# A change to a kernel

A Trainium2 kernel in raw Bass. Each change is traced through the code before it is run; then its result is given, and at the end why.

## The inputs

The reference program's inputs, by name, type and shape:

~~~text
x: float32 [6250, 128]
src: int32 [200000]
dst: int32 [200000]
edge_type_200: int32 [200000]
L0_gnn_emb_rel: float32 [200, 128]
L0_gnn_loop_weight: float32 [128, 128]
L0_gnn_attn_fc_w: float32 [128, 384]
L0_gnn_attn_fc2_w: float32 [1, 128]
L1_gnn_rel_embed: float32 [200, 128]
L1_gnn_W_r1: float32 [128, 128]
L1_gnn_W_sl1: float32 [128, 128]
L1_gnn_W_el1: float32 [128, 128]
L1_gnn_W_r2: float32 [128, 128]
L1_gnn_W_sl2: float32 [128, 128]
L1_gnn_W_el2: float32 [128, 128]
~~~

## The kernel

This version passes the check below. Parts that the changes do not touch are left out, as marked.

~~~python
from contextlib import ExitStack, contextmanager
import concourse.bass as bass
from concourse import mybir
F32 = mybir.dt.float32
BF16 = mybir.dt.bfloat16
I32 = mybir.dt.int32
I16 = mybir.dt.int16
ALU = mybir.AluOpType
ACT = mybir.ActivationFunctionType
AX = mybir.AxisListType.X
P = 128
N, D, R, E = 6250, 128, 200, 200000
R2 = R - P
TN = 125
NT = N // TN
PAIRS = NT // 2
C = 34
HC = C // 2
WIN = C * P
GRAN = 32
EP = 125
EW = E // EP
NS = EW // GRAN
HW = 132
CUTS = ((0, 112), (112, EP))
G = 5
KG = N // G
TG = TN // G
GC = 2
GW = GC * P // GRAN
GB = 128
NGB = -(-KG // GB)
KGP = NGB * GB
HI = NT
CW = G * HI
JB = 5
BT = TG // JB
BCH = JB * GC
HGR = 32
NHG = KGP // HGR
HNODES = HGR * G
XP = 25
NXP = NT // XP
QB = 4
QK = 4
QW = WIN // (QB * QK)
RING = 17
BIG = 1e30
NBK = 4
RD = 5
HH = HI // 2
ND3 = 3 * D
SLOPE = (1.0 / 8.0 + 1.0 / 3.0) / 2.0
EPS = 1e-5
NBMAX = -(-E // WIN)
PADW = -(-(NBMAX * WIN) // P) - E // P + 1
PAD = P * PADW
NODST = 16383.0
GRP = 4
NG = -(-C // GRP)
TGRP = 8
NTG = -(-C // TGRP)
L0_LINKS = 37
assert EP * EW == E and NS * GRAN == EW and NT * TN == N and KG * G == N and TG * G == TN and BT * JB == TG
assert QB * QK * QW == WIN and QW % C == 0 and CW <= 256 and NXP * XP == NT and NBMAX * WIN <= E + PAD
SEQ = {}
for k_ in range(QK):
# ... lines 68 to 78 left out
    def __init__(self, eng, sem, passed):
        self.passed = passed
        self.eng, self.sem, self.base, self.count = eng, sem, 0, 0
    def link(self, ins):
        ins.then_inc(self.sem, 1)
        self.count += 1
        self.eng.wait_ge(self.sem, self.base + self.count)
    def link_alone(self, ins):
        self.link(ins)
        self.eng.nop().then_inc(self.passed, 1)
    @contextmanager
    def turns(self, turn, each, turns):
        outer = self.base + self.count
        self.base, self.count = outer + turn * each, 0
        yield
        assert self.count == each, (self.count, each)
        self.base, self.count = outer + turns * each, 0
def build(nc, x, src, dst, etype, emb_rel, loop_w, fc_w, fc2_w, rel_emb, W_r, W_sl, W_el, out):
    ctx = ExitStack()
    with ctx:
        def sb(name, shape, dt=F32):
            return ctx.enter_context(nc.sbuf_tensor(name, shape, dt))
        def sem(name):
            return ctx.enter_context(nc.semaphore(name))
        def dram(name, shape, dt):
            return nc.dram_tensor(name, shape, dt, kind="Internal").ap()
        d16, e16 = dram("dst16", (E,), I16), dram("etype16", (E,), I16)
        rec = dram("edge_records", (E // GRAN + 6, 2 * GRAN), F32)
        starts = dram("group_starts", (KGP + 8,), F32)
        drs = dram("edge_terms", (2, 3, WIN), F32)
        counts = dram("counts", (NT, P, HI * TN), BF16)
        rows0 = dram("rows0", (N, HW), F32)
        srcp, dstp, etp = (dram(n, (E + PAD,), I32) for n in ("src_padded", "dst_padded", "etype_padded"))
        table = [dram("rows_general", (N, HW), F32), dram("rows1", (N, D), F32), dram("rows2", (N, D), F32)]
        AW = 46460
        arena = sb("arena", [P, AW])
        at_ = [0]
        def here(word):
            at_[0] = word
        def carve(shape, dt=F32):
            n = 1
            for d_ in shape[1:]:
                n *= d_
            size = n
# ... lines 123 to 126 left out
            if dt != F32:
                v_ = v_.bitcast(dt)[:, 0:size]
            names = "abcd"[:len(shape) - 1]
            if len(names) > 1:
                v_ = v_.rearrange("p (%s) -> p %s" % (" ".join(names), " ".join(names)), **dict(zip(names[1:], shape[2:])))
            return v_
        y = carve([P, NT, D])
        CT = carve([P, 2, N], BF16)
# ... lines 135 to 139 left out
        dB = carve([P, WIN], I16)
        eB = carve([P, WIN], I16)
        tohT0 = carve([P, WIN], BF16)
        drow = carve([P, QK, QW])
        REC_AT = at_[0]
        AT = carve([P, HI, TN], BF16)
# ... lines 146 to 148 left out
        hotT, tohT1 = dB.bitcast(BF16), eB.bitcast(BF16)
# ... lines 150 to 154 left out
        dall = carve([P, EW], I32)
        srcl = carve([P, EW], I32)
        ET_AT = at_[0]
        etl = carve([P, EW], I32)
        d16s = carve([P, EW], I16)
        e16s = carve([P, EW], I16)
        ohh = carve([P, NS, NHG], BF16)
        olt = carve([P, NS, HGR + 2], BF16)
        vb = carve([P, ND3])
        smp = carve([P, 4, NS])
        pf = carve([P, HGR + 2])
# ... lines 166 to 177 left out
        qf = carve([P, EW])
        wfc = carve([P, ND3])
        embr = carve([P, 2, D])
        relr = carve([P, 2, D])
        relT = carve([P, R])
        assert at_[0] <= L0_AT + 8976
        here(L0_AT + 8976)
# ... lines 185 to 187 left out
        here(L0_AT + 8976)
        iota_i = carve([P, 256], I32)
        thr_i = carve([P, NT + 1], I32)
        pcol_i = carve([P, 1], I32)
# ... lines 192 to 196 left out
        here(L0_AT)
        hs = [carve([P, NT, ND3], BF16) for _ in range(2)]
        res = carve([P, NT, D])
        ring = carve([P, RD, HH, TN], BF16)
# ... lines 201 to 216 left out
        FS = sb("FS", [P, C])
        LS = sb("LS", [P, C])
# ... lines 219 to 224 left out
        M = sb("M", [P, C])
        z = sb("z", [P, C + 1])
        wexp = sb("wexp", [P, C + 1])
        rowd = sb("rowd", [1, 2, P])
        rowl = sb("rowl", [1, P])
        full = sb("full", [1, 2, P])
        XY = sb("XY", [1, 2, P])
        cfb = sb("cfb", [1, 2, P])
        cc = sb("cc", [P, 2])
        Zd = sb("Zd", [P, 2, 4], BF16)
        Zr = sb("Zr", [P, 2, 4], BF16)
        dpart = sb("dpart", [P, 4])
        fin = sb("fin", [P, 8])
        stat = sb("stat", [P, 6])
        tmp = sb("tmp", [P, 2, D])
        slt = sb("slt", [P, 2, D])
        iotab = sb("iotab", [P, 256], BF16)
        pcol = sb("pcol", [P, 2])
        thrp = sb("thrp", [P, NT])
        thr = sb("thr", [P, NT + 1])
        kcol = sb("kcol", [P, NGB])
        thr5 = sb("thr5", [P, HGR + 2])
        ident = sb("ident", [P, P])
        identb = sb("identb", [P, P], BF16)
        onesb = sb("onesb", [P, 1], BF16)
        ones = sb("ones", [P, P])
        epst = sb("epst", [P, 1])
        w2 = sb("w2", [P, 1])
        wall = sb("wall", [P, 2, ND3])
        wlp = sb("wlp", [P, D + 2])
        relW = sb("relW", [P, 2, 2, ND3], BF16)
        smp_i = smp[:, 3, :].bitcast(I32)
        dnx = sb("dnx", [P, 2], I32)
        vsum = sb("vsum", [P, 4])
        gst = sb("gst", [P, 3, NGB])
        gidx = sb("gidx", [P, NGB], I32)
        plan_i = sb("plan_i", [1, 64], I32)
        okf = sb("okf", [1, 8])
        ok_i = sb("ok_i", [1, 1], I32)
        agg2 = sb("agg2", [P, 2, D])
        endv = sb("endv", [1, 8])
        bank = [ctx.enter_context(nc.psum_tensor(f"bank{i}", [P, 512], F32)) for i in range(8)]
        S = {}
        spare = ("u_done th_ready th_ps cf_ready cf_ps z_ready w_ready wm acc_c fin pb ev oh hotT_ready hot_ready ct_done cte at_stored "
                 "dr_stored ld_dr dr_summed ld_wide self_used self_ps xT xTc relT_ps relT_c relW_ps relW_used deg_ps var recc_ready "
                 "recs_ready st_rec gath0 gath1 ld_w0 ld_w1 ld_xt0 ld_xt1 ld_xt2 x1_ready hT hTc nm h0 h1 r1 res_set hs_ready pd "
                 "sum_read half_done ring0 ring1 ring2 ring3 ring4 h_ready var2 rs2 o_ready").split()
        def s(name):
            if name not in S:
                S[name] = s(spare.pop()) if name.startswith("g_") else sem(name)
            return S[name]
        def seq(*key):
            return SEQ[key]
        def every(t, k):
            return t[k * XP:(k + 1) * XP]
        block = ctx.enter_context(nc.Block())
        def sp_shared(sp):
            for a, b in CUTS:
                sp.dma_start(dall[a:b], dst.rearrange("(p e) -> p e", p=EP)[a:b]).then_inc(s("ld_dst"), 16)
            sp.dma_start(dnx[0:EP - 1, 0:1], dst[EW:E].rearrange("(p e) -> p e", e=EW)[:, 0:1],
                         allow_slow_non_contiguous=True).then_inc(s("ld_dst"), 16)
            for k in range(NXP):
                for a, b in CUTS:
                    sp.dma_start(xin[a:b, k * XP:(k + 1) * XP, :], x.rearrange("(p t) f -> p t f", p=EP)[a:b, k * XP:(k + 1) * XP, :])\
                        .then_inc(s("ld_x%d" % k), 16)
            for a, b in CUTS:
                sp.dma_start(etl[a:b], etype.rearrange("(p e) -> p e", p=EP)[a:b]).then_inc(s("ld_et"), 16)
            for a, b in CUTS:
                sp.dma_start(srcl[a:b], src.rearrange("(p e) -> p e", p=EP)[a:b]).then_inc(s("ld_src"), 16)
# ... lines 294 to 297 left out
            sp.dma_start(tst[0:1, 0, 0:NT + 1], starts[0:KG + 1:TG].rearrange("(a t) -> a t", a=1),
                         allow_slow_non_contiguous=True).then_inc(s("ld_tst"), 16)
            for j in range(2):
                sp.dma_start(gst[:, j, :], starts[j:j + KGP].rearrange("(b p) -> p b", p=GB),
                             allow_slow_non_contiguous=True).then_inc(s("ld_gst"), 16)
            sp.wait_ge(s("d16_ready"), 1)
            for a, b in CUTS:
                sp.dma_start(d16.rearrange("(p e) -> p e", p=EP)[a:b], d16s[a:b]).then_inc(s("st_l16"), 16)
            sp.wait_ge(s("e16_ready"), 1)
            for a, b in CUTS:
                sp.dma_start(e16.rearrange("(p e) -> p e", p=EP)[a:b], e16s[a:b]).then_inc(s("st_l16"), 16)
            for k in range(NXP):
                sp.wait_ge(s("s_ready"), k + 1)
# ... lines 311 to 314 left out
        ROWS_STORED = 16 * 2 * NXP
        def sp_fast(sp):
            def load_lists(t):
                first = sp.value_load(plan_i[0:1, t:t + 1], min_val=0, max_val=E - WIN)
                if t >= 2:
                    sp.wait_ge(s("u_done"), t - 1)
                for a, w in ((src, srcw), (dst, dstw), (etype, etw)):
                    sp.dma_start(w[:, t % 2, :], a[bass.ds(first, WIN)].rearrange("(p c) -> p c", c=C)).then_inc(s("ld_w%d" % (t % 2)), 16)
                sp.dma_start(xt[0:TN, t % 3, :], x[t * TN:(t + 1) * TN]).then_inc(s("ld_xt%d" % (t % 3)), 16)
                return first
            def load_wide(t, first):
                if t >= 1:
                    sp.wait_ge(s("pb"), seq("dr", t - 1, QK - 1) + 1)
                for a, w in ((d16, dB), (e16, eB)):
                    sp.dma_start(w[:], a[bass.ds(first, WIN)].partition_broadcast(P)).then_inc(s("ld_wide"), 16)
            def reshape_terms(t):
                sp.wait_ge(s("ev"), seq("dr", t, QK - 1) + 1)
                for b in range(QB):
                    sp.dma_start(drs[t % 2, :, b * QK * QW:(b + 1) * QK * QW], drow[GRAN * b:GRAN * b + 3].rearrange("p k w -> p (k w)"))\
                        .then_inc(s("dr_stored"), 16)
                sp.wait_ge(s("dr_stored"), 16 * QB * (t + 1))
                if t >= 1:
                    sp.wait_ge(s("dr_summed"), t)
                sp.dma_start(drw[:], drs[t % 2].rearrange("j (p c) -> p j c", c=C)).then_inc(s("ld_dr"), 16)
# ... lines 339 to 371 left out
            for t in (NT - 2, NT - 1):
                sp.wait_ge(s("o_ready"), t + 1)
                sp.dma_start(out[t * TN:(t + 1) * TN], y[0:TN, t, :]).then_inc(s("out_stored"), 16)
            sp.wait_ge(s("out_stored"), 16 * NT)
        def pool_shared(pool):
            pool.iota(iota_i[:], [[1, 256]], base=0, channel_multiplier=0).then_inc(s("iotas"), 1)
            pool.iota(thr_i[:], [[TN, NT + 1]], base=0, channel_multiplier=0).then_inc(s("iotas"), 1)
            pool.iota(kcol_i[:], [[CW * GB, NGB]], base=0, channel_multiplier=CW).then_inc(s("iotas"), 1)
            pool.iota(pcol_i[:], [[0, 1]], base=0, channel_multiplier=1).then_inc(s("iotas"), 1)
            pool.memset(ident[:], 0.0).then_inc(s("pool_c"), 1)
            pool.memset(tri[:], 0.0).then_inc(s("pool_c"), 1)
            pool.wait_ge(s("pool_c"), 1)
            pool.affine_select(out=ident[:], in_=ident[:], compare_op=ALU.not_equal, fill=1.0, base=0,
                               pattern=[[-1, P]], channel_multiplier=1).then_inc(s("consts"), 1)
            pool.wait_ge(s("pool_c"), 2)
            pool.affine_select(out=tri[:], in_=tri[:], compare_op=ALU.is_ge, fill=1.0, base=0,
                               pattern=[[-1, P]], channel_multiplier=1).then_inc(s("tri_ready"), 1)
            pool.wait_ge(s("ld_dst"), 48)
            pool.tensor_copy(d16s[0:EP], dall[0:EP]).then_inc(s("d16_ready"), 1)
            pool.wait_ge(s("ld_et"), 32)
            pool.tensor_copy(e16s[0:EP], etl[0:EP]).then_inc(s("e16_ready"), 1)
        def pool_fast(pool):
            pool.wait_ge(s("st_rows"), ROWS_STORED)
            for t in range(NT):
                q = t % 2
                pool.wait_ge(s("ld_w%d" % q), 48 * (t // 2 + 1))
                if t == 1:
                    pool.wait_ge(s("st_rec"), 48)
                    pool.wait_ge(s("gi_ready"), 1)
                    for b in range(NGB):
                        pool.indirect_dma_start(
                            out=recw[:, b, :, :].rearrange("p a b -> p (a b)"), out_offset=None,
                            in_=rec.rearrange("(a j) r -> a j r", j=GW),
                            in_offset=bass.IndirectOffsetOnAxis(ap=gidx[:, b:b + 1], axis=1)).then_inc(s("ld_rec%d" % b), 16)
                if t >= 2:
                    pool.wait_ge(s("acc_c"), C * (t - 1))
                for c in range(C):
                    pool.indirect_dma_start(
                        out=rows[:, q, c, :], out_offset=None, in_=rows0,
                        in_offset=bass.IndirectOffsetOnAxis(ap=srcw[:, q, c:c + 1], axis=0)).then_inc(s("gath%d" % q), 16)
        def act_shared(act):
            for d_, s_ in ((w2[:], fc2_w.rearrange("a k -> k a")), (wfc[:], fc_w),
                           (embr[0:P, 0, :], emb_rel[0:P]), (embr[0:R2, 1, :], emb_rel[P:R]), (wlp[:, 0:D], loop_w)):
                act.dma_start(d_, s_).then_inc(s("ld_att"), 16)
            for d_, s_ in ((relr[0:P, 0, :], rel_emb[0:P]), (relr[0:R2, 1, :], rel_emb[P:R]),
                           (wall[:, 0, 0:D], W_el[0]), (wall[:, 0, D:2 * D], W_sl[0]), (wall[:, 0, 2 * D:ND3], W_r[0]),
                           (wall[:, 1, 0:D], W_el[1]), (wall[:, 1, D:2 * D], W_sl[1]), (wall[:, 1, 2 * D:ND3], W_r[1])):
                act.dma_start(d_, s_).then_inc(s("ld_wgt"), 16)
            for k in range(NXP):
                act.wait_ge(s("ld_x%d" % k), 32)
                act.activation(xs[0:EP, k * XP:(k + 1) * XP, 0:D], xin[0:EP, k * XP:(k + 1) * XP, :], ACT.Copy).then_inc(s("xs_copied"), 1)
        def act_evac(act, n, o, i):
            act.wait_ge(s("pb"), n + 1)
            act.activation(o, i, ACT.Copy).then_inc(s("ev"), 1)
        def act_fast(act):
            def terms(t):
                if t >= 1:
                    act.wait_ge(s("dr_stored"), 16 * QB * t)
                for k in range(QK):
                    n = seq("dr", t, k)
                    act_evac(act, n, drow[0:99, k, :], bank[4 + n % NBK][0:99, 0:QW])
            def types(t):
                act.wait_ge(s("ct_done"), t + 1)
                act.activation(CT[:, 0, t * TN:(t + 1) * TN], bank[3][:, 0:TN], ACT.Copy).then_inc(s("cte"), 1)
                act.activation(CT[0:R2, 1, t * TN:(t + 1) * TN], bank[3][0:R2, TN:2 * TN], ACT.Copy).then_inc(s("cte"), 1)
            def batch(t, j):
                if j == 0 and t >= 1:
                    act.wait_ge(s("at_stored"), 16 * t)
                for i in range(3):
                    n = seq("cnt", t, 3 * j + i)
                    w = 2 if i < 2 else 1
                    d0 = (j * JB + 2 * i) * G
                    act_evac(act, n, AT[:, :, d0:d0 + w * G], bank[4 + n % NBK][:, 0:w * CW].rearrange("p (d h) -> p h d", h=HI))
            def self_in(t):
                act.wait_ge(s("xT"), t + 1)
                act.activation(nT[:, 0, 0:TN], bank[1][:, 0:TN], ACT.Copy).then_inc(s("xTc"), 1)
            act.wait_ge(s("relT_ps"), 1)
            act.activation(relT[:], bank[2][:, 0:R], ACT.Copy).then_inc(s("relT_c"), 1)
            self_in(0)
            terms(0)
            types(0)
            for t in range(NT):
# ... lines 454 to 465 left out
                if t == 0:
                    types(1)
                    for b in range(NGB):
                        n = seq("idx", b)
                        act_evac(act, n, idx[:, :, b * GB:(b + 1) * GB], bank[4 + n % NBK][:, :].rearrange("p (m g) -> p m g", g=GB))
                    for j in range(BT):
                        batch(0, j)
# ... lines 473 to 483 left out
            def node_t(n):
                act.wait_ge(s("hT"), n + 1)
                act.activation(nT[:, n % 2, 0:TN], bank[n % 2][:, 0:TN], ACT.Copy).then_inc(s("hTc"), 1)
            def node_s(k, t):
                n = k * NT + t
                act.wait_ge(s("nm"), n + 1)
                act.activation(hs[k][0:TN, t, 0:D], bank[2 + n % 2][0:TN, 2 * D:ND3], ACT.Copy).then_inc(s("h0"), 1)
                if n >= 2:
                    act.wait_ge(s("res_set"), n - 1)
                act.activation(slt[0:TN, n % 2, :], bank[2 + n % 2][0:TN, D:2 * D], ACT.Copy, scale=niso[0:TN, t:t + 1]).then_inc(s("h0"), 1)
                act.wait_ge(s("r1"), n + 1)
                act.activation(hs[k][0:TN, t, D:2 * D], tmp[0:TN, n % 2, :], ACT.Copy).then_inc(s("h1"), 1)
# ... lines 496 to 506 left out
        def pe_shared(pe):
            pe.wait_ge(s("ld_att"), 16 * 5)
            pe.matmul(bank[0][:, 0:ND3], w2[:, 0:1].broadcast_to([P, P]), wfc[:], start=True, stop=True).then_inc(s("vb_ps"), 1)
            pe.matmul(bank[1][:, 0:1], wfc[:, D:2 * D], w2[:, 0:1], start=True, stop=True).then_inc(s("vd_ps"), 1)
            pe.wait_ge(s("hist_ready"), 1)
            for m in range(NS):
# ... lines 513 to 515 left out
            pe.wait_ge(s("pf_ready"), 1)
            pe.matmul(bank[2][0:NHG, 64:65], tri[0:NHG, 0:NHG], pf[0:NHG, HGR:HGR + 1], start=True, stop=True).then_inc(s("base_ps"), 1)
            pe.wait_ge(s("bad_ready"), 1)
            pe.matmul(bank[2][0:1, 128:130], ones[:, 0:1], vsum[:, 0:2], start=True, stop=True).then_inc(s("bad_ps"), 1)
        def pe_fast(pe):
            pe.wait_ge(s("consts"), 2)
            pe.wait_ge(s("ld_wgt"), 16 * 8)
            def self_in(t):
                pe.wait_ge(s("ld_xt%d" % (t % 3)), 16 * (t // 3 + 1))
                if t >= 1:
                    pe.wait_ge(s("self_used"), t)
                pe.transpose(bank[1][:, 0:TN], xt[0:TN, t % 3, :], ident[0:TN, 0:TN]).then_inc(s("xT"), 1)
            def self_out(t):
                pe.wait_ge(s("xTc"), t + 1)
                pe.matmul(bank[1][0:TN, P:P + D + 1], nT[:, 0, 0:TN], wlp[:, 0:D + 1], start=True, stop=True).then_inc(s("self_ps"), 1)
            def before(n):
                if n >= NBK:
                    pe.wait_ge(s("ev"), n - NBK + 1)
                return bank[4 + n % NBK]
            def terms(t):
                pe.wait_ge(s("hotT_ready"), t + 1)
                for k in range(QK):
                    n = seq("dr", t, k)
                    b_ = before(n)
                    for b in range(QB):
                        o = b_[GRAN * b:GRAN * b + 3, 0:QW]
                        cs = slice((b * QK + k) * QW, (b * QK + k + 1) * QW)
                        pe.matmul(o, Zd[0:TN, t % 2, 0:3], hotT[0:TN, cs], start=True, stop=False)
                        pe.matmul(o, Zr[:, 0, 0:3], tohT0[:, cs], start=False, stop=False)
                        r = pe.matmul(o, Zr[0:R2, 1, 0:3], tohT1[0:R2, cs], start=False, stop=True)
                    r.then_inc(s("pb"), 1)
            def types(t):
                pe.wait_ge(s("hot_ready"), t + 1)
                if t >= 1:
                    pe.wait_ge(s("cte"), 2 * t)
                for c in range(C):
                    pe.matmul(bank[3][:, 0:TN], toh[:, c, 0:P], hotb[:, c, 0:TN], start=(c == 0), stop=(c == C - 1))
                for c in range(C):
                    r = pe.matmul(bank[3][0:R2, TN:2 * TN], toh[:, c, P:R], hotb[:, c, 0:TN], start=(c == 0), stop=(c == C - 1))
                r.then_inc(s("ct_done"), 1)
            def degree(t):
                pe.wait_ge(s("cte"), 2 * t + 2)
                o = bank[3][0:TN, 2 * P + t:2 * P + t + 1]
                pe.matmul(o, CT[:, 0, t * TN:(t + 1) * TN], onesb[:, 0:1], start=True, stop=False)
                r = pe.matmul(o, CT[0:R2, 1, t * TN:(t + 1) * TN], onesb[0:R2, 0:1], start=False, stop=True)
                if t == NT - 1:
                    r.then_inc(s("deg_ps"), 1)
            def batch(t, j):
                pe.wait_ge(s("oh"), BT * t + j + 1)
                sl = (BT * t + j) % 2
                for i in range(3):
                    n = seq("cnt", t, 3 * j + i)
                    b_ = before(n)
                    for gi in range(2 * i, min(2 * i + 2, JB)):
                        for c in range(GC):
                            r = pe.matmul(b_[:, (gi - 2 * i) * CW:(gi - 2 * i + 1) * CW], ohl[:, sl, gi * GC + c, :], ohm[:, sl, gi * GC + c, :],
                                          start=(c == 0), stop=(c == GC - 1))
                    r.then_inc(s("pb"), 1)
            pe.transpose(bank[2][:, 0:P], relr[:, 0, :], ident[:])
            pe.transpose(bank[2][:, P:R], relr[0:R2, 1, :], ident[0:R2, 0:R2]).then_inc(s("relT_ps"), 1)
            self_in(0)
            self_out(0)
            pe.wait_ge(s("relT_c"), 1)
            for k in range(2):
                pe.matmul(bank[6 + k][:, 0:D], relT[:, 0:P], wall[:, k, 2 * D:ND3], start=True, stop=True)
                pe.matmul(bank[6 + k][0:R2, D:2 * D], relT[:, P:R], wall[:, k, 2 * D:ND3], start=True, stop=True).then_inc(s("relW_ps"), 1)
            pe.wait_ge(s("relW_used"), 1)
            terms(0)
            types(0)
            for t in range(NT):
                q = t % 2
                degree(t)
                if t + 1 < NT:
                    self_in(t + 1)
                pe.wait_ge(s("th_ready"), t + 1)
                pe.matmul(bank[0][0:1, 0:P], lf[:, C - 1:C], ident[:], start=True, stop=True)
                pe.matmul(bank[0][0:1, P:2 * P], lm_in[:, 0:1], ident[:], start=True, stop=True).then_inc(s("th_ps"), 1)
                if t + 1 < NT:
                    self_out(t + 1)
                pe.wait_ge(s("cf_ready"), t + 1)
                pe.matmul(bank[0][:, 2 * P:2 * P + 1], cfb[0:1, 0, :], ones[0:1, 0:1], start=True, stop=True)
                pe.matmul(bank[0][:, 2 * P + 1:2 * P + 2], cfb[0:1, 1, :], ones[0:1, 0:1], start=True, stop=True).then_inc(s("cf_ps"), 1)
                if t >= 1:
                    pe.wait_ge(s("fin"), t)
# ... lines 600 to 624 left out
            def node_t(n, i):
                pe.transpose(bank[n % 2][:, 0:TN], i, ident[0:TN, 0:TN]).then_inc(s("hT"), 1)
            def node_m(k, t):
                n = k * NT + t
                pe.wait_ge(s("hTc"), n + 1)
                if n >= 2:
                    pe.wait_ge(s("r1"), n - 1)
                    pe.wait_ge(s("h0"), 2 * (n - 1))
                pe.matmul(bank[2 + n % 2][0:TN, 0:ND3], nT[:, n % 2, 0:TN], wall[:, k, :], start=True, stop=True).then_inc(s("nm"), 1)
            def product(k, t, between=None):
                n = k * NT + t
                if n >= 2:
                    pe.wait_ge(s("sum_read"), n - 1)
                o = bank[4 + n % 2][0:TN, 0:ND3]
                for h in range(HI):
                    m = 2 * n + h // HH
# ... lines 641 to 649 left out
                pe.matmul(o, CT[:, 0, t * TN:(t + 1) * TN], relW[:, k, 0, :], start=False, stop=False)
                pe.matmul(o, CT[0:R2, 1, t * TN:(t + 1) * TN], relW[0:R2, k, 1, :], start=False, stop=True).then_inc(s("pd"), 1)
            for t in range(NT):
                pe.wait_ge(s("x1_ready"), t + 1)
# ... lines 654 to 658 left out
                def between(h):
                    if t >= 1 and h == 16:
                        pe.wait_ge(s("h_ready"), t)
                        node_t(NT + t - 1, agg2[0:TN, (t - 1) % 2, :])
                    if t >= 1 and h == 24:
                        node_m(1, t - 1)
                product(0, t, between)
            pe.wait_ge(s("h_ready"), NT)
            node_t(2 * NT - 1, agg2[0:TN, (NT - 1) % 2, :])
            node_m(1, NT - 1)
            for t in range(NT):
                product(1, t)
        def dve_shared(v, link):
            v.memset(ones[:], 1.0).then_inc(s("consts"), 1)
            v.memset(onesb[:], 1.0)
            v.memset(epst[:], EPS)
            v.memset(Kx[:], -BIG)
            v.memset(cfb[:], -BIG)
            v.memset(full[:], -BIG)
            v.memset(vsum[:], 0.0)
            v.memset(endv[:], float(E // GRAN))
            v.memset(agg2[:], -1000.0).then_inc(s("pad_ready"), 1)
            v.memset(viol[96:EP, EW - 1:EW], 0.0)
            v.memset(xs[:, :, D + 1:D + 2], 1.0)
            v.memset(xs[:, :, D + 2:HW], 0.0)
            for b in range(4, 8):
                v.memset(bank[b][:], 0.0)
            v.wait_ge(s("iotas"), 4)
            v.tensor_copy(iota[:], iota_i[:])
            v.tensor_copy(iotab[:], iota_i[:])
            v.tensor_copy(thr[:], thr_i[:])
            v.tensor_copy(kcol[:], kcol_i[:])
            v.tensor_scalar(thr5[:], iota_i[:, 0:HGR + 2], float(G), None, ALU.mult)
            link(v.tensor_copy(pcol[:, 0:1], pcol_i[:]))
            v.tensor_scalar(pcol[:, 1:2], pcol[:, 0:1], float(P), None, ALU.add)
            link(v.tensor_scalar(thrp[:], thr[:, 0:NT], pcol[:, 0:1], None, ALU.add))
            v.wait_ge(s("ld_dst"), 48)
            sm, qh, t0, t1 = (smp[0:EP, j, :] for j in range(4))
            link(v.tensor_copy(sm, dall[0:EP, 0:EW:GRAN]))
            link(v.tensor_scalar(qh, sm, 1.0 / HNODES, -0.496, ALU.mult, ALU.add))
            link(v.tensor_copy(smp_i[0:EP], qh))
            link(v.tensor_copy(qh, smp_i[0:EP]))
            link(v.scalar_tensor_tensor(t0, qh, -float(HNODES), sm, ALU.mult, ALU.add))
            link(v.tensor_scalar(t1, t0, 0.0, None, ALU.is_lt))
            link(v.tensor_tensor(qh, qh, t1, ALU.subtract))
            link(v.tensor_scalar(t1, t0, float(HNODES), None, ALU.is_ge))
            link(v.tensor_tensor(qh, qh, t1, ALU.add))
            link(v.scalar_tensor_tensor(t0, qh, -float(HNODES), sm, ALU.mult, ALU.add))
            v.tensor_tensor(ohh[0:EP], qh[:, :, None].broadcast_to([EP, NS, NHG]), iota[0:EP, None, 0:NHG].broadcast_to([EP, NS, NHG]),
                            ALU.is_equal)
            v.tensor_tensor(olt[0:EP, :, 0:HGR + 1], t0[:, :, None].broadcast_to([EP, NS, HGR + 1]),
                            thr5[0:EP, None, 0:HGR + 1].broadcast_to([EP, NS, HGR + 1]), ALU.is_lt).then_inc(s("hist_ready"), 1)
            v.tensor_tensor(viol[0:EP, 0:EW - 1], dall[0:EP, 0:EW - 1], dall[0:EP, 1:EW], ALU.is_gt)
            link(v.tensor_tensor(viol[0:EP - 1, EW - 1:EW], dall[0:EP - 1, EW - 1:EW], dnx[0:EP - 1, 0:1], ALU.is_gt))
            v.tensor_reduce(vsum[0:EP, 0:1], viol[0:EP, :], AX, ALU.add)
            v.wait_ge(s("vb_ps"), 1)
            link(v.tensor_copy(vb[:], bank[0][:, 0:ND3]))
            v.wait_ge(s("vd_ps"), 1)
            v.tensor_copy(wlp[:, D:D + 1], bank[1][:, 0:1])
            v.wait_ge(s("hist_ps"), 1)
            v.tensor_copy(pf[0:NHG, 0:HGR + 1], bank[2][0:NHG, 0:HGR + 1]).then_inc(s("pf_ready"), 1)
            def scores(k):
                v.wait_ge(s("ld_x%d" % k), 32)
                if k >= 1:
                    v.wait_ge(s("s_ready"), k)
                ts = slice(k * XP, (k + 1) * XP)
                link(v.tensor_tensor(prod[0:EP], xin[0:EP, ts, :], vb[0:EP, None, 0:D].broadcast_to([EP, XP, D]), ALU.mult))
                v.tensor_reduce(xs[0:EP, ts, D], prod[0:EP], AX, ALU.add).then_inc(s("s_ready"), 1)
            v.wait_ge(s("base_ps"), 1)
# ... lines 728 to 738 left out
            v.tensor_scalar(gst[:, 2, :], gst[:, 2, :], float(E // GRAN - GW), None, ALU.min)
            link(v.tensor_scalar(tws, tws, float((E - WIN) // GRAN), None, ALU.min))
            v.tensor_copy(gidx[:], gst[:, 2, :]).then_inc(s("gi_ready"), 1)
            v.tensor_scalar(plan_i[0:1, 0:NT], tws, float(GRAN), None, ALU.mult)
            v.tensor_tensor(gst[:, 1, :], gst[:, 1, :], gst[:, 2, :], ALU.subtract)
            link(v.tensor_tensor(tst[0:1, 2, 0:NT], tcnt[:, 1:NT + 1], tws, ALU.subtract))
            v.tensor_scalar(gst[:, 1, :], gst[:, 1, :], float(GW), None, ALU.is_gt)
            link(v.tensor_scalar(tst[0:1, 2, 0:NT], tst[0:1, 2, 0:NT], float(WIN // GRAN), None, ALU.is_gt))
            link(v.tensor_reduce(vsum[:, 1:2], gst[:, 1, :], AX, ALU.add))
            link(v.tensor_reduce(okf[0:1, 0:1], tst[0:1, 2, 0:NT], AX, ALU.add))
            v.nop().then_inc(s("bad_ready"), 1)
            v.wait_ge(s("bad_ps"), 1)
            link(v.tensor_reduce(okf[0:1, 1:2], bank[2][0:1, 128:130], AX, ALU.add))
            link(v.tensor_tensor(okf[0:1, 2:3], okf[0:1, 0:1], okf[0:1, 1:2], ALU.add))
            v.tensor_scalar(ok_i[:], okf[0:1, 2:3], 0.0, None, ALU.is_equal).then_inc(s("ok_ready"), 1)
        def dve_fast(v, link):
            for k in range(2):
                v.wait_ge(s("relW_ps"), k + 1)
                for h, n_ in ((0, P), (1, R2)):
                    w = bank[6 + k][0:n_, h * D:(h + 1) * D]
                    parts = [relW[0:n_, k, h, j * D:(j + 1) * D] for j in range(3)]
                    link(v.tensor_copy(parts[0], w))
                    link(v.tensor_tensor(tmp[0:n_, h, :], w, parts[0], ALU.subtract))
                    link(v.tensor_copy(parts[1], tmp[0:n_, h, :]))
                    link(v.tensor_tensor(parts[2], tmp[0:n_, h, :], parts[1], ALU.subtract))
            v.nop().then_inc(s("relW_used"), 1)
            v.wait_ge(s("consts"), 2)
            v.tensor_copy(identb[:], ident[:])
            def split(col, parts, n_):
                link(v.tensor_copy(parts[:, 0:1], col))
                link(v.tensor_tensor(dpart[0:n_, 0:1], col, parts[:, 0:1], ALU.subtract))
                link(v.tensor_copy(parts[:, 1:2], dpart[0:n_, 0:1]))
                return v.tensor_tensor(parts[:, 2:3], dpart[0:n_, 0:1], parts[:, 1:2], ALU.subtract)
            for h, n_ in ((0, P), (1, R2)):
                link(v.tensor_tensor(tmp[0:n_, h, :], embr[0:n_, h, :], vb[0:n_, 2 * D:ND3], ALU.mult))
                link(v.tensor_reduce(dpart[0:n_, 1:2], tmp[0:n_, h, :], AX, ALU.add))
                link(split(dpart[0:n_, 1:2], Zr[0:n_, h, 0:3], n_))
            def prepare_wide(t):
                v.wait_ge(s("self_ps"), t + 1)
                v.tensor_tensor(y[0:TN, t, :], xt[0:TN, t % 3, :], bank[1][0:TN, P:P + D], ALU.add)
                split(bank[1][0:TN, P + D:P + D + 1], Zd[0:TN, t % 2, 0:3], TN).then_inc(s("self_used"), 1)
                v.wait_ge(s("ld_wide"), 32 * (t + 1))
                link(v.tensor_scalar(rowd[:], dB[0:1, :].rearrange("a (p c) -> a c p", c=C)[:, 0:C:C - 1, :], -BIG, None, ALU.mult))
                v.tensor_tensor(rowl[0:1, 0:P - 1], rowd[0:1, 0, 1:P], rowd[0:1, 1, 0:P - 1], ALU.subtract)
                link(v.tensor_tensor(XY[0:1, 0, :], rowd[0:1, 1, :], rowd[0:1, 0, :], ALU.subtract))
                v.tensor_tensor(full[0:1, 0, 1:P], rowl[0:1, 0:P - 1], XY[0:1, 0, 1:P], ALU.add)
                link(v.tensor_tensor(full[0:1, 1, 0:P - 1], rowl[0:1, 0:P - 1], XY[0:1, 0, 0:P - 1], ALU.add))
                v.tensor_scalar(hotT[:], dB[:], thrp[:, t:t + 1], None, ALU.is_equal)
                v.tensor_scalar(tohT0[:], eB[:], pcol[:, 0:1], None, ALU.is_equal)
                v.tensor_scalar(tohT1[:], eB[:], pcol[:, 1:2], None, ALU.is_equal).then_inc(s("hotT_ready"), 1)
            def paired(hot_, col2, n_):
                w = hot_.shape[-1]
                shape = [P, n_, w // 2, 2]
                return v.tensor_tensor(hot_.rearrange("p c (j t) -> p c j t", t=2),
                                       iotab[:, 0:w].rearrange("p (j t) -> p j t", t=2)[:, None, :, :].broadcast_to(shape),
                                       col2[:, :, None, :].broadcast_to(shape), ALU.is_equal)
            def prepare_edges(t):
                q = t % 2
                v.wait_ge(s("ld_w%d" % q), 48 * (t // 2 + 1))
                v.tensor_scalar(dl2[:], dstw[:, q, :][:, :, None].broadcast_to([P, C, 2]), thr[:, t:t + 1], None, ALU.subtract)
                v.tensor_copy(et2[:], etw[:, q, :][:, :, None].broadcast_to([P, C, 2]))
                link(v.tensor_scalar(dstB[:], dstw[:, q, :], -BIG, None, ALU.mult))
                if t >= 1:
                    v.wait_ge(s("wm"), C * t)
                    v.wait_ge(s("ct_done"), t)
                paired(hotb, dl2, C)
                paired(toh, et2, C).then_inc(s("hot_ready"), 1)
                v.tensor_tensor(Kx[:, 1:C], dstB[:, 1:C], dstB[:, 0:C - 1], ALU.subtract)
                v.tensor_scalar(FS[:], dstB[:], dstB[:, 0:1], None, ALU.subtract)
                link(v.tensor_scalar(LS[:], dstB[:], dstB[:, C - 1:C], -1.0, ALU.subtract, ALU.mult))
            def terms(t):
                v.wait_ge(s("ld_dr"), 16 * (t + 1))
                link(v.tensor_tensor(dr[:], drw[:, 0, :], drw[:, 1, :], ALU.add))
                v.tensor_tensor(dr[:], dr[:], drw[:, 2, :], ALU.add).then_inc(s("dr_summed"), 1)
# ... lines 813 to 832 left out
            def finalize(t):
                a = bank[2]
                v.wait_ge(s("acc_c"), C * (t + 1))
                v.tensor_scalar(fin[0:TN, 1:2], a[0:TN, D + 1:D + 2], 0.5, None, ALU.is_lt)
                link(v.tensor_scalar(fin[0:TN, 0:1], a[0:TN, D + 1:D + 2], 0.5, None, ALU.max))
                link(v.reciprocal(fin[0:TN, 2:3], fin[0:TN, 0:1]))
                v.scalar_tensor_tensor(y[0:TN, t, :], a[0:TN, 0:D], fin[0:TN, 2:3], y[0:TN, t, :], ALU.mult, ALU.add).then_inc(s("fin"), 1)
                v.wait_ge(s("fin"), t + 1)
                link(v.scalar_tensor_tensor(y[0:TN, t, :], xt[0:TN, t % 3, :], fin[0:TN, 1:2], y[0:TN, t, :], ALU.mult, ALU.add))
                link(v.bn_stats(stat[0:TN, :], y[0:TN, t, :]))
                v.bn_aggr(mv[0:TN, t, :], stat[0:TN, :])
            def batch(t, j):
                n = BT * t + j
                if j == 0:
                    for kind in range(2):
                        r = v.tensor_copy(idx2[:, t % 2, kind, :].rearrange("p (g c t) -> p c g t", c=GC, t=2),
                                          idx[:, kind * GC:(kind + 1) * GC, t * TG:(t + 1) * TG][:, :, :, None].broadcast_to([P, GC, TG, 2]))
                    link(r)
                if n >= 2:
# ... lines 852 to 856 left out
            def records():
# ... lines 858 to 868 left out
                v.scalar_tensor_tensor(recs[0:EP, :, GRAN:2 * GRAN], a.rearrange("p (j r) -> p j r", r=GRAN), -float(TN),
                                       i_.rearrange("p (j r) -> p j r", r=GRAN), ALU.mult, ALU.add)
                v.scalar_tensor_tensor(recs[0:EP, :, 0:GRAN], dall[0:EP].rearrange("p (j r) -> p j r", r=GRAN), float(HI),
                                       a.rearrange("p (j r) -> p j r", r=GRAN), ALU.mult, ALU.add).then_inc(s("recs_ready"), 1)
            v.wait_ge(s("st_rows"), ROWS_STORED)
# ... lines 874 to 917 left out
            def node_in(k, t):
                n = k * NT + t
                b_ = bank[2 + n % 2]
                v.wait_ge(s("nm"), n + 1)
                v.wait_ge(s("h0"), 2 * n + 2)
                v.scalar_tensor_tensor(res[0:TN, t, :], b_[0:TN, 0:D], iso[0:TN, t:t + 1], slt[0:TN, n % 2, :], ALU.mult, ALU.add)\
                    .then_inc(s("res_set"), 1)
                if n >= 2:
                    v.wait_ge(s("hs_ready"), n - 1)
                v.tensor_tensor(tmp[0:TN, n % 2, :], b_[0:TN, 2 * D:ND3], hs[k][0:TN, t, 0:D], ALU.subtract).then_inc(s("r1"), 1)
            def node_out(k, t):
                n = k * NT + t
                v.wait_ge(s("h1"), n + 1)
                v.tensor_tensor(hs[k][0:TN, t, 2 * D:ND3], tmp[0:TN, n % 2, :], hs[k][0:TN, t, D:2 * D], ALU.subtract)\
                    .then_inc(s("hs_ready"), 1)
# ... lines 933 to 944 left out
            def gather_sum(k, t):
                n = k * NT + t
                o = agg2[0:TN, t % 2, :]
                v.wait_ge(s("pd"), n + 1)
                b_ = bank[4 + n % 2]
                if k == 0 and t >= 2:
                    v.wait_ge(s("hTc"), NT + t - 1)
                link(v.scalar_tensor_tensor(o, b_[0:TN, 0:D], norm[0:TN, t:t + 1], res[0:TN, t, :], ALU.mult, ALU.add))
                link(v.scalar_tensor_tensor(o, b_[0:TN, D:2 * D], norm[0:TN, t:t + 1], o, ALU.mult, ALU.add))
                v.scalar_tensor_tensor(o, b_[0:TN, 2 * D:ND3], norm[0:TN, t:t + 1], o, ALU.mult, ALU.add).then_inc(s("sum_read"), 1)
                v.wait_ge(s("sum_read"), n + 1)
                return v.scalar_tensor_tensor(o, o, SLOPE, o, ALU.mult, ALU.max)
# ... lines 957 to 963 left out
            def normalised(t):
                v.wait_ge(s("rs2"), t + 1)
                link(v.reciprocal(rstd[0:TN, t:t + 1], rstd[0:TN, t:t + 1]))
                v.tensor_scalar(y[0:TN, t, :], y[0:TN, t, :], mv[0:TN, t, 0:1], rstd[0:TN, t:t + 1], ALU.subtract, ALU.mult)\
                    .then_inc(s("o_ready"), 1)
# ... lines 969 to 1012 left out
        def g_tile(t_, i):
            return t_[:, bass.ds(i, 1), :].rearrange("p a f -> p (a f)")
        def sp_general(sp):
            sp.wait_ge(s("g_start"), 1)
            sp.dma_start(g_wfc[:], fc_w).then_inc(s("g_ld"), 16)
            sp.dma_start(g_emb[0:P, 0, :], emb_rel[0:P]).then_inc(s("g_ld"), 16)
            sp.dma_start(g_emb[0:R2, 1, :], emb_rel[P:R]).then_inc(s("g_ld"), 16)
            sp.dma_start(g_rel[0:P, 0, :], rel_emb[0:P]).then_inc(s("g_ld"), 16)
            sp.dma_start(g_rel[0:R2, 1, :], rel_emb[P:R]).then_inc(s("g_ld"), 16)
            sp.dma_start(g_wloop[:, 0:D], loop_w).then_inc(s("g_ld"), 16)
            sp.dma_start(g_xs[0:TN, :, 0:D], x.rearrange("(t p) f -> p t f", p=TN)).then_inc(s("g_ld"), 16)
# ... lines 1024 to 1031 left out
            def lists(b, *pairs):
                for a, w in pairs:
                    sp.dma_start(w[:, 0, :], a[bass.ds(b * WIN, WIN)].rearrange("(p c) -> p c", c=C)).then_inc(s("g_win"), 16)
            with sp.Fori(0, NT) as i:
                with sp.Fori(0, NBMAX) as b:
# ... lines 1037 to 1067 left out
        def act_general(act):
            def nodes(k):
                with act.Fori(0, NT) as i:
                    act.wait_ge(s("g_tp%d" % k), i + 1)
                    act.activation(nT[:, 0, :], bank[0][:, 0:P], ACT.Copy).then_inc(s("g_xt%d" % k), 1)
            nodes(0)
            with act.Fori(0, NT) as i:
                act.wait_ge(s("g_ct"), 1)
                act.sem_clear(s("g_ct"))
                act.activation(g_cT[:, 0, :], bank[5][:, 0:P], ACT.Copy)
                act.activation(g_cT[0:R2, 1, :], bank[5][0:R2, P:2 * P], ACT.Copy).then_inc(s("g_ctc"), 1)
                act.wait_ge(s("g_er"), 1)
                act.sem_clear(s("g_er"))
# ... lines 1081 to 1106 left out
        def pe_general(pe):
# ... lines 1108 to 1112 left out
            pe.transpose(bank[5][:, 0:P], g_emb[:, 0, :], ident[:])
            pe.transpose(bank[5][:, P:R], g_emb[0:R2, 1, :], ident[0:R2, 0:R2]).then_inc(s("g_v3"), 1)
            pe.wait_ge(s("g_vr"), 1)
            pe.matmul(bank[6][:, 0:R], g_vrb[:], g_embT[:], start=True, stop=True).then_inc(s("g_v3"), 1)
            def nodes(k, rhs, width):
                with pe.Fori(0, NT) as i:
                    pe.wait_ge(s("g_sg%d" % k), i + 1)
                    pe.transpose(bank[0][:, 0:P], slt[:, 0, :], ident[:]).then_inc(s("g_tp%d" % k), 1)
                    pe.wait_ge(s("g_xt%d" % k), i + 1)
                    pe.matmul(bank[1][:, 0:width], nT[:, 0, :], rhs, start=True, stop=True).then_inc(s("g_mp%d" % k), 1)
            nodes(0, g_wloop[:], D + 2)
            pe.wait_ge(s("g_low"), 1)
            pe.transpose(bank[4][0:1, 0:P], g_small[:, 0:1], ident[:]).then_inc(s("g_low_ps"), 1)
            pe.wait_ge(s("g_low"), 2)
            pe.matmul(bank[4][:, 256:257], ones[0:1, :], g_small[0:1, 2:3], start=True, stop=True).then_inc(s("g_low_ps"), 1)
            with pe.Fori(0, NT) as i:
                with pe.Fori(0, NBMAX) as b:
# ... lines 1130 to 1136 left out
                pe.transpose(bank[5][:, 0:P], g_cacc[:, 0:P], ident[:])
                pe.transpose(bank[5][0:R2, P:2 * P], g_cacc[:, P:R], ident[:]).then_inc(s("g_ct"), 1)
                pe.wait_ge(s("g_ctc"), 1)
                pe.sem_clear(s("g_ctc"))
                pe.matmul(bank[5][:, 2 * P:3 * P], g_rel[:, 0, :], g_cT[:, 0, :], start=True, stop=False)
                pe.matmul(bank[5][:, 2 * P:3 * P], g_rel[0:R2, 1, :], g_cT[0:R2, 1, :], start=False, stop=True).then_inc(s("g_er"), 1)
            with pe.Fori(0, NBMAX) as b:
                pe.wait_ge(s("g_up"), 1)
# ... lines 1145 to 1172 left out
            for k in (1, 2):
# ... lines 1174 to 1181 left out
                with pe.Fori(0, NT) as i:
# ... lines 1183 to 1186 left out
                    pe.sem_clear(s("g_fs"))
                    pe.matmul(bank[6][0:TN, 0:D], g_sT[:, 0:TN], wall[:, k - 1, 2 * D:ND3], start=True, stop=True).then_inc(s("g_fo"), 1)
        def dve_general(v):
            gc = [0]
            def link(ins):
                ins.then_inc(s("g_seq"), 1)
                gc[0] += 1
                v.wait_ge(s("g_seq"), gc[0])
            def turn_over(*names):
                for n_ in names:
                    v.sem_clear(s("g_" + n_))
                v.sem_clear(s("g_seq"))
                gc[0] = 0
            v.wait_ge(s("st_rows"), ROWS_STORED)
            v.wait_ge(s("xs_copied"), NXP)
            for n_, c_ in (("ld_wgt", 128), ("ld_att", 80), ("ld_src", 32), ("st_l16", 64)):
                v.wait_ge(s(n_), c_)
            v.memset(g_xs[96:P, :, :], 0.0)
            v.memset(g_up[:], 0.0)
# ... lines 1206 to 1311 left out
                    def max_of(o, top):
                        link(v.scalar_tensor_tensor(t0, top, low1, bt, ALU.add, ALU.add))
                        link(v.scalar_tensor_tensor(o, t0, 0.01, t0, ALU.mult, ALU.max))
# ... lines 1315 to 1354 left out
            def layer_norm(k):
                v.wait_ge(s("rs"), 2 if k == 0 else 3)
                if k == 0:
                    v.reciprocal(norm[0:TN], norm[0:TN])
                link(v.reciprocal(rstd[0:TN], rstd[0:TN]))
                turn_over()
                with v.Fori(0, NT) as i:
                    one = bass.ds(i, 1)
                    a = g_acc[0:TN, one, 0:D].rearrange("p a f -> p (a f)")
                    v.tensor_scalar(a, a, mv[0:TN, one, 0:1].rearrange("p a f -> p (a f)"), rstd[0:TN, one],
                                    ALU.subtract, ALU.mult).then_inc(s("g_ns1") if k == 0 else s("g_fin"), 1)
# ... lines 1366 to 1429 left out
        def _(sp):
            sp_shared(sp)
            sp.wait_ge(s("ok_ready"), 1)
            ok = sp.value_load(ok_i[0:1, 0:1], min_val=0, max_val=1)
            with sp.If(ok):
                sp_fast(sp)
            with sp.Else():
                sp_general(sp)
        @block.gpsimd
        def _(pool):
            pool_shared(pool)
            pool.wait_ge(s("ok_ready"), 1)
            ok = pool.value_load(ok_i[0:1, 0:1], min_val=0, max_val=1)
            with pool.If(ok):
                pool_fast(pool)
            with pool.Else():
                pool_general(pool)
        @block.scalar
        def _(act):
            act_shared(act)
            act.wait_ge(s("ok_ready"), 1)
            ok = act.value_load(ok_i[0:1, 0:1], min_val=0, max_val=1)
            with act.If(ok):
                act_fast(act)
            with act.Else():
                act_general(act)
        @block.tensor
        def _(pe):
            pe_shared(pe)
            pe.wait_ge(s("ok_ready"), 1)
            ok = pe.value_load(ok_i[0:1, 0:1], min_val=0, max_val=1)
            with pe.If(ok):
                pe_fast(pe)
            with pe.Else():
                pe_general(pe)
        @block.vector
        def _(v):
            ch = Chain(v, s("dve_seq"), s("dve_passed"))
            dve_shared(v, ch.link)
            v.wait_ge(s("ok_ready"), 1)
            ok = v.value_load(ok_i[0:1, 0:1], min_val=0, max_val=1)
            with v.If(ok):
                dve_fast(v, ch.link)
            with v.Else():
                dve_general(v)
_INS = ['x', 'src', 'dst', 'edge_type_200', 'L0_gnn_emb_rel', 'L0_gnn_loop_weight', 'L0_gnn_attn_fc_w', 'L0_gnn_attn_fc2_w',
        'L1_gnn_rel_embed', 'L1_gnn_W_r1', 'L1_gnn_W_sl1', 'L1_gnn_W_el1', 'L1_gnn_W_r2', 'L1_gnn_W_sl2', 'L1_gnn_W_el2']
def kernel(**inputs):
# ... lines 1478 to 1483 left out
    for name in _INS:
        v = _np.ascontiguousarray(inputs[name])
        arrays[f"in_{name}_dram"] = v
        a[name] = nc.dram_tensor(f"in_{name}_dram", v.shape, _mybir.dt.from_np(v.dtype), kind="ExternalInput").ap()
    out = nc.dram_tensor("out_0_dram", (N, D), F32, kind="ExternalOutput").ap()
# ... lines 1489 to 1495 left out
~~~

## The check

Each version is built for the chip and then run in the instruction-level simulator with its race detector on. The run must end, and the outputs must be finite and agree with the reference within bounds. A version can fail by a data race, a semaphore race, a deadlock, NaN or inf, wrong values, a read of memory that it has not written, or a refusal by the build. The simulator fills memory that was never written with NaN and refuses most reads of bytes that still belong to an earlier tile. The race detector takes semaphore waits and drains, with what follows from them, as order. Queue order serves between TensorE's matmuls and transposes, except in the row-tile case below; on another engine it does not order a compute instruction's write after an earlier compute instruction's read, whatever the distance. It also counts as data races, when nothing orders them, two engines on one PSUM bank and 32-partition quadrant, reads included; two matmuls from different row tiles of one tiling mode into one bank and quadrant; and two Pool instructions in which different Q7 cores both read or both write the same 16 partitions, the cores being counted from each operand's start partition. A wait on an engine's compute instruction covers its earlier compute instructions. Most reads of SBUF or PSUM bytes last written under another tensor's name are refused, padding included.

## Change 1, to the kernel above

~~~diff
--- before.py
+++ after.py
@@ -46,6 +46,7 @@
 QW = WIN // (QB * QK)
 RING = 17
 BIG = 1e30
+SHIFT = 128.0
 NBK = 4
 RD = 5
 HH = HI // 2
@@ -240,6 +241,7 @@
         slt = sb("slt", [P, 2, D])
         iotab = sb("iotab", [P, 256], BF16)
         pcol = sb("pcol", [P, 2])
+        thr2 = sb("thr2", [P, NT + 2, 2], I16)
         thrp = sb("thrp", [P, NT])
         thr = sb("thr", [P, NT + 1])
         kcol = sb("kcol", [P, NGB])
@@ -264,6 +266,10 @@
         agg2 = sb("agg2", [P, 2, D])
         endv = sb("endv", [1, 8])
         bank = [ctx.enter_context(nc.psum_tensor(f"bank{i}", [P, 512], F32)) for i in range(8)]
+        thrq_w = bank[1][:, 384:386 + NT]
+        thrq = thrq_w.bitcast(I16)
+        iotap_w = bank[0][:, 384:512]
+        iotap = iotap_w.bitcast(BF16)
         S = {}
         spare = ("u_done th_ready th_ps cf_ready cf_ps z_ready w_ready wm acc_c fin pb ev oh hotT_ready hot_ready ct_done cte at_stored "
                  "dr_stored ld_dr dr_summed ld_wide self_used self_ps xT xTc relT_ps relT_c relW_ps relW_used deg_ps var recc_ready "
@@ -387,9 +393,9 @@
             pool.affine_select(out=tri[:], in_=tri[:], compare_op=ALU.is_ge, fill=1.0, base=0,
                                pattern=[[-1, P]], channel_multiplier=1).then_inc(s("tri_ready"), 1)
             pool.wait_ge(s("ld_dst"), 48)
-            pool.tensor_copy(d16s[0:EP], dall[0:EP]).then_inc(s("d16_ready"), 1)
+            pool.tensor_scalar(d16s[0:EP], dall[0:EP], SHIFT, None, ALU.add).then_inc(s("d16_ready"), 1)
             pool.wait_ge(s("ld_et"), 32)
-            pool.tensor_copy(e16s[0:EP], etl[0:EP]).then_inc(s("e16_ready"), 1)
+            pool.tensor_scalar(e16s[0:EP], etl[0:EP], SHIFT, None, ALU.add).then_inc(s("e16_ready"), 1)
         def pool_fast(pool):
             pool.wait_ge(s("st_rows"), ROWS_STORED)
             for t in range(NT):
@@ -685,13 +691,17 @@
                 v.memset(bank[b][:], 0.0)
             v.wait_ge(s("iotas"), 4)
             v.tensor_copy(iota[:], iota_i[:])
-            v.tensor_copy(iotab[:], iota_i[:])
+            link(v.tensor_copy(iotab[:], iota_i[:]))
+            v.tensor_copy(iotap_w[:, 0:128], iotab[:, 0:256].bitcast(F32))
             v.tensor_copy(thr[:], thr_i[:])
             v.tensor_copy(kcol[:], kcol_i[:])
             v.tensor_scalar(thr5[:], iota_i[:, 0:HGR + 2], float(G), None, ALU.mult)
             link(v.tensor_copy(pcol[:, 0:1], pcol_i[:]))
             v.tensor_scalar(pcol[:, 1:2], pcol[:, 0:1], float(P), None, ALU.add)
             link(v.tensor_scalar(thrp[:], thr[:, 0:NT], pcol[:, 0:1], None, ALU.add))
+            v.tensor_scalar(thr2[:, 0:NT, :], thrp[:, :, None].broadcast_to([P, NT, 2]), SHIFT, None, ALU.add)
+            link(v.tensor_scalar(thr2[:, NT:NT + 2, :], pcol[:, :, None].broadcast_to([P, 2, 2]), SHIFT, None, ALU.add))
+            link(v.tensor_copy(thrq_w[:, 0:NT + 2], thr2[:].rearrange("p t k -> p (t k)").bitcast(F32)))
             v.wait_ge(s("ld_dst"), 48)
             sm, qh, t0, t1 = (smp[0:EP, j, :] for j in range(4))
             link(v.tensor_copy(sm, dall[0:EP, 0:EW:GRAN]))
@@ -773,6 +783,10 @@
                 link(v.tensor_tensor(tmp[0:n_, h, :], embr[0:n_, h, :], vb[0:n_, 2 * D:ND3], ALU.mult))
                 link(v.tensor_reduce(dpart[0:n_, 1:2], tmp[0:n_, h, :], AX, ALU.add))
                 link(split(dpart[0:n_, 1:2], Zr[0:n_, h, 0:3], n_))
+            def matches(out_, list_, two):
+                shape = [P, WIN // 2, 2]
+                return v.tensor_tensor(out_.rearrange("p (j t) -> p j t", t=2), list_.rearrange("p (j t) -> p j t", t=2),
+                                       two[:, None, :].broadcast_to(shape), ALU.is_equal)
             def prepare_wide(t):
                 v.wait_ge(s("self_ps"), t + 1)
                 v.tensor_tensor(y[0:TN, t, :], xt[0:TN, t % 3, :], bank[1][0:TN, P:P + D], ALU.add)
@@ -783,14 +797,14 @@
                 link(v.tensor_tensor(XY[0:1, 0, :], rowd[0:1, 1, :], rowd[0:1, 0, :], ALU.subtract))
                 v.tensor_tensor(full[0:1, 0, 1:P], rowl[0:1, 0:P - 1], XY[0:1, 0, 1:P], ALU.add)
                 link(v.tensor_tensor(full[0:1, 1, 0:P - 1], rowl[0:1, 0:P - 1], XY[0:1, 0, 0:P - 1], ALU.add))
-                v.tensor_scalar(hotT[:], dB[:], thrp[:, t:t + 1], None, ALU.is_equal)
-                v.tensor_scalar(tohT0[:], eB[:], pcol[:, 0:1], None, ALU.is_equal)
-                v.tensor_scalar(tohT1[:], eB[:], pcol[:, 1:2], None, ALU.is_equal).then_inc(s("hotT_ready"), 1)
+                matches(hotT, dB, thrq[:, 2 * t:2 * t + 2])
+                matches(tohT0, eB, thrq[:, 2 * NT:2 * NT + 2])
+                matches(tohT1, eB, thrq[:, 2 * NT + 2:2 * NT + 4]).then_inc(s("hotT_ready"), 1)
             def paired(hot_, col2, n_):
                 w = hot_.shape[-1]
                 shape = [P, n_, w // 2, 2]
                 return v.tensor_tensor(hot_.rearrange("p c (j t) -> p c j t", t=2),
-                                       iotab[:, 0:w].rearrange("p (j t) -> p j t", t=2)[:, None, :, :].broadcast_to(shape),
+                                       iotap[:, 0:w].rearrange("p (j t) -> p j t", t=2)[:, None, :, :].broadcast_to(shape),
                                        col2[:, :, None, :].broadcast_to(shape), ALU.is_equal)
             def prepare_edges(t):
                 q = t % 2
~~~

### Trace

1. The diff, in order:
- `SHIFT = 128.0`, a constant.
- `thr2`, a new SBUF tensor [P, 52, 2] of int16, 208 bytes per partition.
- `thrq_w` is bank 1, columns 384 to 435, with `thrq` its int16 view. `iotap_w` is bank 0, columns 384 to 511, with `iotap` its bf16 view of 256 elements.
- `pool_shared`: the copies into `d16s` and `e16s` become an add of 128. The semaphores `d16_ready` and `e16_ready` are unchanged.
- `dve_shared`: the `iotab` copy is linked, `iotap_w` is filled from `iotab`, `thr2` is filled from `thrp` and `pcol`, and `thrq_w` is filled from `thr2`.
- `dve_fast`: a new helper `matches` replaces three `tensor_scalar` compares in `prepare_wide`, reading `thrq` from bank 1.
- `paired` reads `iotap` from bank 0 in place of `iotab`.

2. Space. The addition is 208 bytes per partition and two views of existing PSUM banks. The growth is small and some allocations are left out, so no total is formed.

3. Shapes and views. `thr2[:]` flattened is 104 int16 elements, 208 bytes, or 52 fp32 words. `thrq_w[:, 0:NT + 2]` is 52 words, and 384 + 52 = 436, below 512. `iotab[:, 0:256].bitcast(F32)` is 128 words and `iotap_w` is 512 - 384 = 128 words. In `matches`, `WIN // 2` is 4352 / 2 = 2176 pairs. For t = 49 the slice is 98:100, then 100:102 and 102:104 for the two type columns. All are in bounds.

4. Do the copies through fp32 keep the bits? A pair (128, 128) of int16 is 0x00800080, whose fp32 exponent field is 1, so it is a normal number. The largest value is 49*125 + 127 + 128 = 6380, 0x18EC, also normal and far from NaN. For bf16 pairs (2j, 2j+1), the high half is the odd number, such as 0x3F80 for 1.0, so the word is normal. No subnormal or NaN arises, and the shift of 128 is what ensures that. The PSUM writes are of 4-byte dtype, which the Trainium skill's PSUM page requires of VectorE.

5. Operand rules. `matches` takes `dB` or `eB` from SBUF and one operand from PSUM; `paired` takes `iotap` from PSUM and `dl2` or `et2` from SBUF. One PSUM tensor input per VectorE instruction is allowed, at any dtype aligned to its element; the offset of `thrq[:, 2t]` is a multiple of 4 bytes.

6. Values. `d16` holds dst + 128 and `thrq` holds t*125 + p + 128, so equality is unchanged. `e16` holds type + 128 against pcol + 128 and pcol + 256. Int16 holds at most 6249 + 128 = 6377. `rowd` is made from `dB` times -BIG; its printed uses (`rowl`, `XY`) are differences of two such values, so the shift cancels up to rounding and equal nodes still give exactly zero. Any readers of `d16` in the general path would be in left-out lines and no claim is made on them.

7. Is the DVE fill ordered on its own engine? `link(v.tensor_copy(iotab[:], iota_i[:]))` makes the queue wait before `iotap_w` is read from `iotab`. `thrp` is linked before `thr2`. The second `thr2` write is linked, and a wait on an engine's compute instruction covers its earlier compute instructions, so the first half is covered too. `thrq_w` is linked as well. The chain on DVE is complete.

8. Who else touches bank 0 during that prologue? `pe_shared` opens with `pe.wait_ge(s("ld_att"), 16 * 5)` and then `pe.matmul(bank[0][:, 0:ND3], ...)`, which writes columns 0 to 383 on all 128 partitions, then `pe.matmul(bank[1][:, 0:1], ...)` on all 128 partitions. `ld_att` is incremented five times by 16, by the DMAs that ACT issues at the start of `act_shared`; those DMAs wait for nothing printed before them, being the first statement of that function.

9. What does DVE wait for before `v.tensor_copy(iotap_w[:, 0:128], ...)`? Only `v.wait_ge(s("iotas"), 4)` from Pool, plus its own link. Pool's iotas wait for nothing from TensorE. In the other direction, TensorE waits only on `ld_att`, and no DVE increment precedes those DMAs. DVE's first printed wait on TensorE is `v.wait_ge(s("vb_ps"), 1)`, which comes after the `ld_dst` wait and the whole histogram block, far below the new writes. So the bank 0 fill and the first matmul have no path between them either way.

10. Do disjoint columns help? The matmul covers columns 0 to 383 and the fill covers 384 to 511, so no byte overlaps. The Trainium skill's PSUM page says that two engines on the same bank and 32-partition quadrant collide even at disjoint columns, and the check counts that pair as a race. Both span all four quadrants. The same holds for the `thrq_w` write to bank 1 against the `vd_ps` matmul, which follows the same single wait.

11. Did the earlier code have this contact? There, DVE's prologue memsets touch `bank[b]` for b in 4 to 7 only, while `pe_shared`'s printed lines use banks 0, 1 and 2, and DVE reads bank 0 after `vb_ps`. The contact is new.

12. Fast path, bank 1. `prepare_wide(t)` increments `self_used` on the last instruction of `split`, before the three `matches` that read bank 1. TensorE's `self_in(t + 1)` waits only `self_used` at t + 1, the `ld_xt` load and program-order items, then transposes into bank 1. For t = 0, DVE may be in `matches` for tile 0. `terms(0)` waits `hotT_ready` before the loop, which orders that trip. ACT's `self_in` reads of bank 1 are another contact; the call sites of `prepare_wide` for later trips are left out, so this remains a further possible fault.

13. Fast path, bank 0. `paired` reads `iotap` in `prepare_edges(t)`, and probably in left-out `batch`, while TensorE writes `bank[0][0:1, 0:P]` after `th_ready` and `bank[0][:, 2 * P:2 * P + 1]` after `cf_ready`. Whether those waits cover each read depends on unseen lines. The prologue finding does not need it.

14. First matmuls and stored data: `start=True` clears written-bits of the bank, not its data, so `iotap` and `thrq` would survive later groups. Values are not the trouble.

15. Weighing. No build refusal and no wrong arithmetic appears in the printed lines. The fault met first is the unordered pair in the prologue: TensorE's `vb_ps` matmul into bank 0 against DVE's copy into `iotap_w`, with the like pair in bank 1. It holds on every run, since order is judged by semaphores rather than by timing. The forecast is a data race on a PSUM bank.

Verdict before the run: it fails with a data race (chance of passing: 3 in 100).

### Result

The version failed with a data race.

~~~text
PsumBankConflict: PSUM bank conflict (core 0): PE WRITE(bank0) and the earlier DVE WRITE(bank0) both use PSUM bank 0, partitions 0-31, and nothing orders them: the earlier instruction is DVE instruction #19 and engine PE is only synchronized with DVE instructions through #0.
Prior Instruction I-35295 : DVE TensorCopy wait:S[dve_seq]>=1 out=[dt.float32@bank0_set+384:[[512, 128], [1, 128]]] in=[dt.float32@iotab_set:[[128, 128], [1, 128]]] 
Current Instruction I-14739 :  PE Matmult wait:S[ld_att]>=80 out=[dt.float32@bank0_set:[[512, 128], [1, 384]]] in=[dt.float32@arena_set+20338:[[46460, 128], [1, 384]], dt.float32@w2_set:[[1, 128], [0, 128]]] start_tensor_calc=True stop_tensor_calc=True tile_size=(128, 128) tile_position=(0, 0)  update:S[vb_ps]++1
~~~

## Trying a fix

Steps 8 to 10 found this. DVE instruction #19 fills `iotap_w` (`bank0_set+384`); the `vb_ps` matmul, waiting only `ld_att` >= 80, knows DVE through #0. Moving the `hist_ready` wait above both matmuls covers that fill and `thrq_w`; DVE reaches it without TensorE.

~~~diff
--- before.py
+++ after.py
@@ -513,7 +513,7 @@
         def pe_shared(pe):
             pe.wait_ge(s("ld_att"), 16 * 5)
+            pe.wait_ge(s("hist_ready"), 1)
             pe.matmul(bank[0][:, 0:ND3], w2[:, 0:1].broadcast_to([P, P]), wfc[:], start=True, stop=True).then_inc(s("vb_ps"), 1)
             pe.matmul(bank[1][:, 0:1], wfc[:, D:2 * D], w2[:, 0:1], start=True, stop=True).then_inc(s("vd_ps"), 1)
-            pe.wait_ge(s("hist_ready"), 1)
             for m in range(NS):
                 r = pe.matmul(bank[2][0:NHG, 0:HGR + 1], ohh[0:EP, m, :], olt[0:EP, m, 0:HGR + 1], start=(m == 0), stop=(m == NS - 1))
~~~

Both prologue fills precede the `hist_ready` increment, and DVE waits `vb_ps` only after it, so no deadlock arises. In bank 1, `terms(t)` likely waits `hotT_ready` before `self_in(t + 1)`, covering `matches`. The remaining risk is `iotap` in `batch`, whose calls are left out: a read between `th_ready` and `th_ps`, or `cf_ready` and `cf_ps`, would collide in bank 0. A pass is somewhat more likely than not. Chance of passing: 60 in 100.

The patched version passed the check.

The run confirms that the moved `hist_ready` wait cures the race, though the version was not run on a chip. It orders more than needed: `hist_ready` also covers the histogram block, so both matmuls give up their freedom to overlap it; an increment right after the `thrq_w` fill, waited for in the same place, would order both pairs, though that was not run. The forecast on `terms(t)` and `batch` guessed at left-out calls, and `batch` was not the only remaining risk: the printed `prepare_edges` reads `iotap` through `paired`, and its call sites are left out too. The run reported no conflict, but which branch it took, fast or general, is not printed.

## Why change 1 failed

The rule, from the check and the Trainium skill's PSUM page, goes by bank and 32-partition quadrant, so disjoint columns need an order as much as shared ones. Before the change DVE first touched banks 0 and 1 after `vb_ps` and `vd_ps`, and those waits were the protection.

If the accesses overlap on a chip, the run would be harmed: that page gives `PSUM_COLLISION`, with VectorE writes colliding with TensorE mostly dropped. Whether they would overlap in time was not measured.

The trace in hindsight. The forecast before the first run was right. Steps 8 to 10 decided it, and step 11's contrast holds.

One figure is loose: step 6's int16 maximum of 6377 is that of `d16` alone, while `thr2`, also int16, reaches the 6380 of step 4; both fit, so nothing rests on it. Step 4 is loose in one clause: the shift of 128 keeps the int16 pairs from being subnormal, while the bf16 pairs take no shift and are normal through their odd high half.

The like pair in bank 1 was not reached by the message; the same missing wait makes it likely, and the moved wait covers it too. Steps 12 and 13 rested on left-out call sites. The patched version keeps both views where they were, and the check reported no conflict; that settles these steps only if the run took the fast path, which is not printed. For step 12, `self_used` is indeed raised before `matches` reads bank 1, but `terms(t)` waits for `hotT_ready`, which the last `matches` raises; if `terms(t)` is queued before `self_in(t + 1)`, as is likely, that wait supplies the order.

To carry over. When a change parks constants in unused columns of a PSUM bank, list every other engine's access, read or write, to that bank in the same 32-partition quadrants, prologue included, and find what orders each one; disjoint columns give no protection.
